# Transformer layer: linear attention, feed-forward network and layer normalisations

A Trainium2 kernel in raw Bass, and a series of changes to it. Each change is traced through the code, then its result is given.

The kernel handles 8 batches of 1024 rows as 16 groups of four 128-row tiles, and every compute engine runs the same sequence of steps from -2 to 15. In step `n` the groups `n + 2`, `n + 1`, `n`, `n - 1` and `n - 2` are at successive stages, from the transpose of `X` to the last normalisation. The tensor engine turns tiles and multiplies into PSUM banks, with operands split into `f32r` high and low parts for the attention product and the first feed-forward product. The activation engine squares, takes square roots and copies out of PSUM, while the vector and pool engines compute statistics, reciprocals and elementwise sums. Buffers such as `st3`, `rstd4` and `turn_ps` exist once, and counting semaphores raised by the instructions that write and read them order each reuse.

## The inputs

The reference program's inputs, by name, type and shape:

~~~text
L0_attn_x: float32 [8, 1024, 128]
L0_attn_Wq: float32 [128, 128]
L0_attn_bq: float32 [128]
L0_attn_Wk1: float32 [128, 128]
L0_attn_bk1: float32 [128]
L0_attn_Wk2: float32 [128, 128]
L0_attn_bk2: float32 [128]
L0_attn_Wv1: float32 [128, 128]
L0_attn_bv1: float32 [128]
L0_attn_Wv2: float32 [128, 128]
L0_attn_bv2: float32 [128]
L0_attn_g1: float32 [16]
L0_attn_g2: float32 [16]
L0_attn_g3: float32 [16]
L0_attn_g4: float32 [16]
L0_attn_ln_g: float32 [128]
L0_attn_ln_b: float32 [128]
L0_attn_Wo: float32 [128, 128]
L0_attn_bo: float32 [128]
L0_ffn_router_w: float32 [8, 128]
L0_ffn_router_b: float32 [8]
L0_ffn_w1: float32 [8, 128, 512]
L0_ffn_b1: float32 [8, 512]
L0_ffn_w2: float32 [8, 512, 128]
L0_ffn_b2: float32 [8, 128]
L0_ffn_gamma: float32 [128]
L0_ffn_beta: float32 [128]
~~~

## The kernel

This version passes the check below. Parts that the changes do not touch are left out, as marked.

~~~python
from contextlib import ExitStack
import concourse.bass as bass
from concourse import mybir
BATCHES, SEQ, C, HEADS, FF = 8, 1024, 128, 16, 512
HEAD = C // HEADS
EPS = 1e-5
TILE = 128
SEQ_TILES = SEQ // TILE
TILES = 4
GROUP = TILES * TILE
SEQ_GROUPS = SEQ // GROUP
GROUPS = BATCHES * SEQ_GROUPS
FCH = FF // 128
XW = C + 2
EARLY = 5
def build(nc, x, Wq, bq, Wk1, bk1, Wk2, bk2, Wv1, bv1, Wv2, bv2, g1, g2, g3, g4, ln_g, ln_b, Wo, bo,
          w1, b1, w2, b2, gamma, beta, out):
    f32 = mybir.dt.float32
    f32r = mybir.dt.float32r
    ALU = mybir.AluOpType
    ACT = mybir.ActivationFunctionType
    x_v = x.rearrange("b (p t) c -> b p t c", t=SEQ_TILES)
    out_v = out.rearrange("b (p t) c -> b p t c", t=SEQ_TILES)
    ctx = ExitStack()
    with ctx:
        def sb(name, shape, dt=f32):
            return ctx.enter_context(nc.sbuf_tensor(name, shape, dt))
        def bank(name):
            return ctx.enter_context(nc.psum_tensor(name, [128, 512], f32))
        def sem(name):
            return ctx.enter_context(nc.semaphore(name))
# ... lines 32 to 60 left out
        eps_col = sb("eps_col", [128, 1])
        warm = sb("warm", [128, 1])
        minus = sb("minus", [128, TILES])
        X = sb("X", [128, BATCHES, SEQ_TILES, XW])
        G_sb = sb("G_sb", [128, BATCHES, XW])
        E_sb = sb("E_sb", [128, 2, 128])
        V_sb = sb("V_sb", [128, 2, 128])
        S_sb = sb("S_sb", [128, 2, 128])
        gv = sb("gv", [128, 2, 128])
        T_sb = sb("T_sb", [128, 2, 128])
        S12 = sb("S12", [128, 128])
        S12g = sb("S12g", [128, 2, 128])
        M_half = sb("M_half", [128, 128])
        M_sb = sb("M_sb", [128, 128])
        PT_sb = sb("PT_sb", [128, XW])
        PQ_hi = sb("PQ_hi", [128, 512], f32r)
        PQ_lo = sb("PQ_lo", [128, 256], f32r)
        xT_hi = sb("xT_hi", [128, GROUP], f32r)
        xT_lo = sb("xT_lo", [128, GROUP], f32r)
        z_sq = sb("z_sq", [128, TILES, C])
        z_sum = sb("z_sum", [128, TILES])
        xu = [sb(f"xu{i}", [128, TILES, C]) for i in range(2)]
        std1 = sb("std1", [128, TILES])
        rstd1 = sb("rstd1", [128, TILES])
        st2 = sb("st2", [128, TILES // 2, 6])
        std2 = sb("std2", [128, TILES])
        rstd2 = sb("rstd2", [128, TILES])
        x1 = sb("x1", [128, TILES, C])
        x1T_hi = sb("x1T_hi", [128, GROUP], f32r)
        x1T_lo = sb("x1T_lo", [128, GROUP], f32r)
        x1b2 = [sb(f"x1b2{i}", [128, TILES, C]) for i in range(2)]
        x1beta = [sb(f"x1beta{i}", [128, TILES, C]) for i in range(2)]
        hT = sb("hT", [128, FCH, GROUP])
        st3 = sb("st3", [128, TILES // 2, 6])
        std3 = sb("std3", [128, TILES])
        rstd3 = sb("rstd3", [128, TILES])
        y2n = sb("y2n", [128, TILES, C])
        y2g = sb("y2g", [128, TILES, C])
        y3 = [sb(f"y3{i}", [128, TILES, C]) for i in range(2)]
        st4 = sb("st4", [128, TILES // 2, 6])
        std4 = sb("std4", [128, TILES])
        rstd4 = sb("rstd4", [128, TILES])
        mr4 = sb("mr4", [128, TILES])
        nb4 = sb("nb4", [128, TILES])
        res = [sb(f"res{i}", [128, TILES, C]) for i in range(2)]
        turn_ps = bank("turn_ps")
        z_ps = [bank("z_ps0"), bank("z_ps1")]
        up_ps = [bank("up_ps0"), bank("up_ps1"), bank("up_ps2")]
        down_ps = bank("down_ps")
        prep_ps = bank("prep_ps")
        last_ps = [down_ps[:, 0:2 * C], prep_ps[:, 0:2 * C]]
        vec_ps = z_ps[0][:, 0:67]
        late_ps = z_ps[1][:, 128:134]
        u_ps = z_ps[0][:, 128:256]
        zw_ps = z_ps[1][:, 0:128]
        kv_ps = z_ps[1][:, :].rearrange("p (j c) -> p j c", c=128)
        kv_loaded = sem("kv_loaded")
        bv_loaded = sem("bv_loaded")
        vec_loaded = sem("vec_loaded")
        vec_turned = sem("vec_turned")
        late_loaded = sem("late_loaded")
        late_turned = sem("late_turned")
        late_ready = sem("late_ready")
        PQfix_out = sem("PQfix_out")
        cols_ready = sem("cols_ready")
        bo_loaded = sem("bo_loaded")
        qo_loaded = sem("qo_loaded")
        ffn_rows = sem("ffn_rows")
        x_loaded = [sem(f"x_loaded{b}") for b in range(BATCHES)]
        res_free = [sem("res_free0"), sem("res_free1")]
        const_set = sem("const_set")
        consts = sem("consts")
        kv_turned = sem("kv_turned")
        o_turned = sem("o_turned")
        lnb_ready = sem("lnb_ready")
        WoT_ready = sem("WoT_ready")
        center_ready = sem("center_ready")
        A_ready = sem("A_ready")
        u_done = sem("u_done")
        zw_done = sem("zw_done")
        zw_ready = sem("zw_ready")
        nbv_ready = sem("nbv_ready")
        masks_ready = sem("masks_ready")
        AqT_ready = sem("AqT_ready")
        u_ready = sem("u_ready")
        gram_done = sem("gram_done")
        ev_done = sem("ev_done")
        s_done = sem("s_done")
        pt_done = sem("pt_done")
        p_done = sem("p_done")
        xT_done = sem("xT_done")
        z_done = sem("z_done")
        x1T_done = sem("x1T_done")
        up_done = sem("up_done")
        down_done = sem("down_done")
        G_out = sem("G_out")
        PT_out = sem("PT_out")
        PQhi_out = sem("PQhi_out")
        xThi_out = sem("xThi_out")
        sq_out = sem("sq_out")
        std1_out = sem("std1_out")
        std2_out = sem("std2_out")
        std3_out = sem("std3_out")
        std4_out = sem("std4_out")
        x1hi_out = sem("x1hi_out")
        relu_out = sem("relu_out")
        EV_out = sem("EV_out")
        S_out = sem("S_out")
        w1_split = sem("w1_split")
        x1lo_out = sem("x1lo_out")
        xTlo_out = sem("xTlo_out")
        PQlo_out = sem("PQlo_out")
        r1_out = sem("r1_out")
        y1_out = sem("y1_out")
        st2_out = sem("st2_out")
        r2_out = sem("r2_out")
        x1_out = sem("x1_out")
        y2_out = sem("y2_out")
        st3_out = sem("st3_out")
        r3_out = sem("r3_out")
        y2n_out = sem("y2n_out")
        st4_out = sem("st4_out")
        r4_out = sem("r4_out")
        mr4_out = sem("mr4_out")
        nb4_out = sem("nb4_out")
        res_out = sem("res_out")
        end_y2 = sem("end_y2")
        end_st3 = sem("end_st3")
        end_std3 = sem("end_std3")
        end_r3 = sem("end_r3")
        end_y2n = sem("end_y2n")
        end_y2g = [sem("end_y2g0"), sem("end_y2g1")]
        end_y3 = [sem("end_y30"), sem("end_y31")]
        end_st4 = sem("end_st4")
        end_std4 = sem("end_std4")
        end_r4 = sem("end_r4")
        end_res = sem("end_res")
        xu_out = sem("xu_out")
        m_step = sem("m_step")
        M_out = sem("M_out")
        x1b2_out = sem("x1b2_out")
        x1beta_out = sem("x1beta_out")
        y2g_out = sem("y2g_out")
        y3_out = sem("y3_out")
        def wait(eng, s, value):
            if isinstance(value, int) and value <= 0:
                return
            eng.wait_ge(s, value)
        def two(stats, k):
            return stats[:, :, k:6:3]
        def pairs(t, i):
            return t[:, 2 * i:2 * i + 2, :].rearrange("p t c -> p c t")
        def y1_tile(t):
            return z_ps[t // 2][:, t % 2 * 256 + C:t % 2 * 256 + 256]
        def y1_pairs(i):
            return z_ps[i][:, :].rearrange("p (t c) -> p c t", c=2 * C)[:, C:2 * C, :]
        def y2_tile(t):
            return down_ps[:, t * C:(t + 1) * C]
        def y2_pairs(i):
            return down_ps[:, 2 * i * C:(2 * i + 2) * C].rearrange("p (t c) -> p c t", c=C)
        def y2_last(h, t):
            return last_ps[h][:, t * C:(t + 1) * C]
        def row(v):
            return v.rearrange("(o c) -> o c", o=1)
        def spread(v):
            return v.rearrange("(o c) -> o c", o=1).to_broadcast([128, C])
        def gram_bank(b):
            return {1: up_ps[2], 2: up_ps[0], 3: up_ps[1], 4: up_ps[0]}.get(b, prep_ps)
        def ev_bank(b):
            return up_ps[2] if b == 1 else prep_ps
        def rows(t, n=TILES):
            return t.unsqueeze(1).to_broadcast([128, n, 128])
        def head_cols():
            return head_mask[:, :].rearrange("p (h j) -> p h j", j=HEAD).unsqueeze(1).to_broadcast([128, 4, HEADS, HEAD])
        def half_y3(eng, h):
            two_tiles, own = slice(2 * h, 2 * h + 2), (GROUPS - 1) % 2
            eng.wait_ge(end_y2n, h + 1)
            eng.tensor_tensor(y2g[:, two_tiles, :], y2n[:, two_tiles, :], rows(gamma_rows[:, :], 2), ALU.mult).then_inc(end_y2g[h], 1)
            eng.wait_ge(end_y2g[h], 1)
            eng.wait_ge(x1beta_out, GROUPS)
            eng.tensor_tensor(y3[own][:, two_tiles, :], y2g[:, two_tiles, :], x1beta[own][:, two_tiles, :], ALU.add).then_inc(end_y3[h], 1)
        def s_out(dve, b):
            wait(dve, EV_out, b + 1)
            wait(dve, s_done, b + 1)
            for j in range(2):
                last = dve.scalar_tensor_tensor(out=S_sb[:, j, :], in0=V_sb[:, 1 - j, :],
                                                scalar=cols[:, j:j + 1],
                                                in1=prep_ps[:, j * 128:(j + 1) * 128],
                                                op0=ALU.mult, op1=ALU.add)
            last.then_inc(S_out, 1)
# ... lines 251 to 267 left out
        class Step:
            def __init__(self, n):
                self.n, self.s = n, n % 2
                def has(k):
                    return 0 <= n + k < GROUPS
                self.cur, self.prev, self.prev2 = has(0), has(-1), has(-2)
                self.last = n == GROUPS - 1
                self.nxt, self.nxt2 = has(1), has(2)
                self.prep = n == -1 or (n != 0 and n % 2 == 0 and has(2))
                self.ready = 1 if n == 0 else self.prepared() if self.prep and n != -1 else None
                self.gram = n % 2 == 1 and has(3) and self.seq(3) >= EARLY
            def prepared(self):
                return self.n + 2 if self.n < 0 else self.seq(2)
            def seq(self, k):
                return (self.n + k) // SEQ_GROUPS
        def run_steps(body):
            for n in range(-2, GROUPS):
                body(Step(n))
        VECTORS = 16 * (4 + 3)
        LATE_VECTORS = 16 * 3
        FFN_ROWS = 16 * 5
# ... lines 289 to 291 left out
            def load_x(b):
                sp.dma_start(X[:, b, :, 0:C], x_v[b, :, :, :]).then_inc(x_loaded[b], 16)
# ... lines 294 to 300 left out
            def store(b):
                for g in range(1 if b == BATCHES - 1 else SEQ_GROUPS):
                    wait(sp, res_out, b * SEQ_GROUPS + (g + 1))
                    sp.dma_start(out_v[b, :, g * TILES:(g + 1) * TILES, :], res[g][:, :, :]).then_inc(res_free[g], 16)
# ... lines 305 to 313 left out
        def _(pool):
# ... lines 315 to 349 left out
            def result_bias(m):
                wait(pool, r4_out, m + 1)
                wait(pool, res_out, m)
                pool.tensor_tensor(mr4[:, :].rearrange("p (i t) -> p i t", t=2), two(st4, 1),
                                   rstd4[:, :].rearrange("p (i t) -> p i t", t=2), ALU.mult).then_inc(mr4_out, 1)
                wait(pool, mr4_out, m + 1)
                pool.tensor_tensor(nb4[:, :], mr4[:, :], minus[:, :], ALU.mult).then_inc(nb4_out, 1)
            def body(st):
                n, s = st.n, st.s
                if st.prep and st.n >= 0:
                    prepare(pool, st.prepared())
                    if st.prev2:
                        result_bias(n - 2)
                if st.prev and not st.last:
                    wait(pool, y2n_out, n)
                    pool.tensor_tensor(y2g[:, :, :], y2n[:, :, :], rows(gamma_rows[:, :]), ALU.mult).then_inc(y2g_out, 1)
# ... lines 366 to 368 left out
                    pool.tensor_tensor(y3[(s - 1) % 2][:, :, :], y2g[:, :, :], x1beta[(s - 1) % 2][:, :, :], ALU.add).then_inc(y3_out, 1)
                if st.prev2 and not st.prep:
                    result_bias(n - 2)
                if st.nxt2:
                    m = n + 2
                    b, g = st.seq(2), s
# ... lines 375 to 380 left out
                if st.n == -1:
                    prepare(pool, 1)
                if st.nxt:
                    m = n + 1
                    wait(pool, x1_out, m + 1)
# ... lines 386 to 394 left out
        def _(act):
# ... lines 396 to 406 left out
            def less_bv():
                act.wait_ge(bv_loaded, 16 * 2)
                act.activation(nbv_rows[:, 0, :], bv_rows[:, 1, :], ACT.Copy, scale=float(SEQ))
                act.activation(nbv_rows[:, 1, :], bv_rows[:, 0, :], ACT.Copy, scale=float(SEQ)).then_inc(nbv_ready, 1)
            def output_weights():
                act.wait_ge(consts, 2)
                act.wait_ge(late_ready, 1)
                act.activation(lnb_wide[:, :], ones[:, :], ACT.Copy, scale=cols[:, 4:5]).then_inc(lnb_ready, 1)
                act.wait_ge(o_turned, 1)
                act.activation(WoT[:, :], down_ps[:, 0:128], ACT.Copy).then_inc(WoT_ready, 1)
                act.activation(Wog[:, :], down_ps[:, 0:128], ACT.Copy, scale=cols[:, 3:4]).then_inc(WoT_ready, 1)
                act.wait_ge(zw_done, 1)
                act.activation(center[:, 1, :], zw_ps, ACT.Copy).then_inc(zw_ready, 1)
            def std(src, dst, done, scale):
                act.activation(dst[:, :], src, ACT.Sqrt, bias=eps_col[:, :], scale=scale).then_inc(done, 1)
            def squares(m):
                wait(act, r1_out, m)
                for t in range(TILES):
                    if t % 2 == 0:
                        wait(act, z_done, m * 2 + (t // 2 + 1))
                    act.activation(z_sq[:, t, :], z_ps[t // 2][:, t % 2 * 256:t % 2 * 256 + C], ACT.Square,
                                   accum_out=z_sum[:, t:t + 1]).then_inc(sq_out, 1)
                wait(act, sq_out, m * TILES + TILES)
                std(z_sum[:, :], std1, std1_out, 1.0 / C)
            def PT_copy(b):
                wait(act, pt_done, b + 1)
                wait(act, p_done, b)
                act.activation(PT_sb[:, :], prep_ps[:, 0:XW], ACT.Copy).then_inc(PT_out, 1)
            def PQ_upper(b):
                wait(act, p_done, b + 1)
                wait(act, z_done, b * (SEQ_GROUPS * 2))
                act.activation(PQ_hi[:, :], prep_ps[:, :], ACT.Copy).then_inc(PQhi_out, 1)
            def result(m, buf, q):
                wait(act, nb4_out, m + 1)
                wait(act, res_free[buf], 16 * (q + 1))
                for t in range(TILES):
                    last = act.activation(res[buf][:, t, :], y3[buf][:, t, :], ACT.Identity,
                                          scale=rstd4[:, t:t + 1], bias=nb4[:, t:t + 1])
                last.then_inc(res_out, 1)
            def xT_upper(m):
                wait(act, xT_done, m + 1)
                wait(act, z_done, m * 2)
                wait(act, xTlo_out, m)
                act.activation(xT_hi[:, :], turn_ps[:, :], ACT.Copy).then_inc(xThi_out, 1)
            def gram_out(b):
                wait(act, gram_done, b + 1)
                act.activation(G_sb[:, b, :], gram_bank(b)[:, 0:XW], ACT.Copy).then_inc(G_out, 1)
            def relu(st, k):
                n = st.n
                wait(act, up_done, n * FCH + (k + 1))
                act.activation(hT[:, k, :], up_ps[k % len(up_ps)][:, :], ACT.Relu, bias=cols[:, 5 + k:6 + k]).then_inc(relu_out, 1)
            def body(st):
                n, s = st.n, st.s
                if st.n == -2:
                    gram_out(0)
                    less_bv()
                    xT_upper(0)
                    output_weights()
                    gram_out(1)
                if st.prev:
                    wait(act, st3_out, n)
                    std(two(st3, 2), std3, std3_out, 1.0 / C)
                if st.nxt:
                    squares(n + 1)
                if st.cur:
                    if st.n == 0:
                        act.wait_ge(ffn_rows, FFN_ROWS)
                    relu(st, 0)
                    relu(st, 1)
                    relu(st, 2)
                    relu(st, 3)
                if st.nxt2 and st.n >= 0:
                    xT_upper(n + 2)
                if st.n == -1:
                    xT_upper(1)
                    gram_out(2)
                    gram_out(3)
                if st.nxt:
                    wait(act, st2_out, n + 2)
                    wait(act, r2_out, n + 1)
                    std(two(st2, 2), std2, std2_out, 1.0 / C)
                if st.prev2:
                    wait(act, st4_out, n - 1)
                    std(two(st4, 2), std4, std4_out, 1.0 / C)
                if st.prep:
                    PT_copy(st.prepared())
                if st.ready is not None:
                    PQ_upper(st.ready)
                if st.prev2:
                    result(n - 2, s % 2, st.seq(-2))
                if st.nxt:
                    m = n + 1
                    wait(act, x1T_done, m + 1)
                    wait(act, up_done, m * FCH)
                    wait(act, x1lo_out, m)
                    act.activation(x1T_hi[:, :], turn_ps[:, :], ACT.Copy).then_inc(x1hi_out, 1)
                if st.n == -1:
                    gram_out(4)
                if st.gram:
                    gram_out(st.seq(3))
            run_steps(body)
            def half_std(stats, dst, h, ready, done):
                act.wait_ge(ready, h + 1)
                act.activation(dst[:, 2 * h:2 * h + 2], stats[:, h, 2:6:3], ACT.Sqrt,
                               bias=eps_col[:, :], scale=1.0 / C).then_inc(done, 1)
            half_std(st3, std3, 0, end_st3, end_std3)
            act.wait_ge(st4_out, GROUPS - 1)
            std(two(st4, 2), std4, std4_out, 1.0 / C)
            half_std(st3, std3, 1, end_st3, end_std3)
            result(GROUPS - 2, GROUPS % 2, BATCHES - 1)
            half_std(st4, std4, 0, end_st4, end_std4)
            half_std(st4, std4, 1, end_st4, end_std4)
        @block.vector
        def _(dve):
            dve.wait_ge(consts, 2)
            dve.tensor_tensor(center[:, 0, :], center[:, 0, :], ident[:, :], ALU.add).then_inc(center_ready, 1)
            dve.wait_ge(kv_turned, 1)
            dve.tensor_tensor(A_kv[:, 0:2, :], kv_ps[:, 0:2, :], rows(ident[:, :], 2), ALU.add)
            dve.tensor_tensor(A_kv[:, 2, :], kv_ps[:, 0, :], ident[:, :], ALU.add)
            dve.tensor_tensor(A_kv[:, 3:5, :], kv_ps[:, 2:4, :], rows(ident[:, :], 2), ALU.add).then_inc(A_ready, 1)
            dve.wait_ge(vec_turned, 1)
            dve.tensor_copy(g_rows[:, :, :].rearrange("p i h -> p (i h)"), vec_ps[:, 3:67])
            dve.tensor_copy(cols[:, 0:3], vec_ps[:, 0:3]).then_inc(cols_ready, 1)
            def factors():
                dve.wait_ge(cols_ready, 1)
                dve.tensor_copy(AqT[:, C:C + 1], cols[:, 2:3])
                dve.wait_ge(late_turned, 1)
                dve.tensor_copy(cols[:, 3:9], late_ps).then_inc(late_ready, 1)
                dve.wait_ge(qo_loaded, 16 * 2)
                dve.tensor_tensor(AqT[:, 0:C], w_raw[:, 5, :], ident[:, :], ALU.add).then_inc(AqT_ready, 1)
            def u_row():
                dve.wait_ge(u_done, 1)
                dve.wait_ge(bo_loaded, 16)
                dve.tensor_tensor(u_rows[:, :], u_ps, bo_rows[:, :], ALU.add).then_inc(u_ready, 1)
            def stats(of_pair, st, done):
                for i in range(TILES // 2):
                    last = dve.bn_stats(st[:, i, :], of_pair(i))
                last.then_inc(done, 1)
            def normalize(dst, of_tile, st, rstd, done):
                for t in range(TILES):
                    last = dve.tensor_scalar(dst[:, t, :], of_tile(t), st[:, t // 2, 3 * (t % 2) + 1:3 * (t % 2) + 2],
                                             rstd[:, t:t + 1], ALU.subtract, ALU.mult)
                last.then_inc(done, 1)
            def split_w1():
                dve.wait_ge(ffn_rows, FFN_ROWS)
                dve.tensor_copy(w1_hi[:, :], w1_sb[:, :]).then_inc(w1_split, 1)
                dve.wait_ge(w1_split, 1)
                dve.tensor_tensor(w1_lo[:, :], w1_sb[:, :], w1_hi[:, :].bitcast(f32), ALU.subtract).then_inc(w1_split, 1)
            def xT_rest(m):
                wait(dve, xThi_out, m + 1)
                dve.tensor_tensor(xT_lo[:, :], turn_ps[:, :], xT_hi[:, :].bitcast(f32), ALU.subtract).then_inc(xTlo_out, 1)
            def PQ_rest(b):
                wait(dve, PQhi_out, b + 1)
                dve.tensor_tensor(PQ_lo[:, :], prep_ps[:, 0:256], PQ_hi[:, 0:256].bitcast(f32), ALU.subtract).then_inc(PQlo_out, 1)
                dve.tensor_tensor(PQ_hi[64:128, 256:512], prep_ps[64:128, 256:512],
                                  PQ_hi[64:128, 256:512].bitcast(f32), ALU.subtract).then_inc(PQfix_out, 1)
            def y3_stats(m, buf):
                wait(dve, y3_out, m + 1)
                wait(dve, mr4_out, m)
                stats(lambda i: pairs(y3[buf], i), st4, st4_out)
            def result_factors(m):
                wait(dve, std4_out, m + 1)
                wait(dve, res_out, m)
                dve.reciprocal(rstd4[:, :], std4[:, :]).then_inc(r4_out, 1)
            def result_bias_here(m):
                dve.wait_ge(r4_out, m + 1)
                dve.scalar_tensor_tensor(out=nb4[:, :].rearrange("p (i t) -> p i t", t=2), in0=two(st4, 1), scalar=-1.0,
                                         in1=rstd4[:, :].rearrange("p (i t) -> p i t", t=2),
                                         op0=ALU.mult, op1=ALU.mult).then_inc(nb4_out, 1)
            def add_y2(n, s):
                wait(dve, down_done, n + 1)
                wait(dve, x1b2_out, n + 1)
                dve.tensor_tensor(down_ps[:, :].rearrange("p (t c) -> p t c", c=C), down_ps[:, :].rearrange("p (t c) -> p t c", c=C),
                                  x1b2[s % 2][:, :, :], ALU.add).then_inc(y2_out, 1)
            def body(st):
                n, s = st.n, st.s
                if st.prev:
                    wait(dve, std3_out, n)
                    dve.reciprocal(rstd3[:, :], std3[:, :]).then_inc(r3_out, 1)
                    wait(dve, r3_out, n)
                    wait(dve, y2g_out, n - 1)
                    normalize(y2n, y2_tile, st3, rstd3, y2n_out)
                if st.prep:
                    b = st.prepared()
                    wait(dve, ev_done, b + 1)
                    wait(dve, s_done, b)
                    wait(dve, M_out, b * 2)
                    if b == 0:
                        dve.wait_ge(bv_loaded, 16 * 2)
                    dve.scalar_tensor_tensor(out=E_sb[:, :, :].rearrange("p j c -> p (j c)"),
                                             in0=bv_rows[:, 0:2, :].rearrange("p j c -> p (j c)"),
                                             scalar=G_sb[:, b, C:C + 1], in1=ev_bank(b)[:, 0:256],
                                             op0=ALU.mult, op1=ALU.add)
                    if b == 0:
                        dve.wait_ge(nbv_ready, 1)
                    dve.tensor_tensor(V_sb[:, :, :].rearrange("p j c -> p (j c)"), ev_bank(b)[:, 256:512],
                                      nbv_rows[:, :, :].rearrange("p j c -> p (j c)"), ALU.add).then_inc(EV_out, 1)
                if st.n == -2:
                    factors()
                if st.prev2:
                    y3_stats(n - 2, s % 2)
                if st.n == -1:
                    split_w1()
                if st.prep and st.n != -2:
                    s_out(dve, st.prepared())
                if st.n == -2:
                    prepare(dve, 0)
                    u_row()
                    xT_rest(0)
                    PQ_rest(0)
                if st.nxt:
                    m = n + 1
                    wait(dve, std1_out, m + 1)
                    dve.reciprocal(rstd1[:, :], std1[:, :]).then_inc(r1_out, 1)
                    wait(dve, r1_out, m + 1)
                    wait(dve, xu_out, m + 1)
                    for t in range(TILES):
                        last = dve.scalar_tensor_tensor(out=y1_tile(t), in0=y1_tile(t),
                                                        scalar=rstd1[:, t:t + 1], in1=xu[(s + 1) % 2][:, t, :],
                                                        op0=ALU.mult, op1=ALU.add)
                    last.then_inc(y1_out, 1)
                    wait(dve, y1_out, m + 1)
                    stats(y1_pairs, st2, st2_out)
                if st.nxt2 and st.n >= -1:
                    xT_rest(n + 2)
                if st.nxt:
                    m = n + 1
                    wait(dve, std2_out, m + 1)
                    dve.reciprocal(rstd2[:, :], std2[:, :]).then_inc(r2_out, 1)
                if st.prev2:
                    result_factors(n - 2)
                if st.nxt:
                    m = n + 1
                    wait(dve, r2_out, m + 1)
                    wait(dve, x1T_done, m)
                    wait(dve, x1beta_out, m)
                    normalize(x1, y1_tile, st2, rstd2, x1_out)
                if st.last:
                    wait(dve, y2n_out, n)
                    dve.tensor_tensor(y2g[:, :, :], y2n[:, :, :], rows(gamma_rows[:, :]), ALU.mult).then_inc(y2g_out, 1)
                    wait(dve, y2g_out, n)
                    wait(dve, res_out, n - 2)
                    dve.tensor_tensor(y3[(s - 1) % 2][:, :, :], y2g[:, :, :], x1beta[(s - 1) % 2][:, :, :], ALU.add).then_inc(y3_out, 1)
                if st.ready is not None and st.n >= 0:
                    PQ_rest(st.ready)
                if st.cur and st.nxt2:
                    add_y2(n, s)
                if st.cur and st.nxt2:
                    wait(dve, y2_out, n + 1)
                    stats(y2_pairs, st3, st3_out)
                if st.nxt:
                    m = n + 1
                    wait(dve, x1hi_out, m + 1)
                    wait(dve, up_done, m * FCH)
                    dve.tensor_tensor(x1T_lo[:, :], turn_ps[:, :], x1T_hi[:, :].bitcast(f32), ALU.subtract).then_inc(x1lo_out, 1)
                if st.cur and not st.nxt2 and not st.last:
                    add_y2(n, s)
                if st.cur and not st.nxt2 and not st.last:
                    wait(dve, y2_out, n + 1)
                    stats(y2_pairs, st3, st3_out)
            run_steps(body)
            half = [slice(0, 2), slice(2, 4)]
            own = (GROUPS - 1) % 2
            def half_y2(h):
                dve.wait_ge(down_done, GROUPS + h)
                dve.wait_ge(x1b2_out, GROUPS)
                own_ps = last_ps[h].rearrange("p (t c) -> p t c", c=C)
                dve.tensor_tensor(own_ps, own_ps,
                                  x1b2[own][:, half[h], :], ALU.add).then_inc(end_y2, 1)
                dve.wait_ge(end_y2, h + 1)
                dve.bn_stats(st3[:, h, :], last_ps[h].rearrange("p (t c) -> p c t", c=C)).then_inc(end_st3, 1)
            def half_y2n(h):
                dve.wait_ge(end_std3, h + 1)
                dve.reciprocal(rstd3[:, half[h]], std3[:, half[h]]).then_inc(end_r3, 1)
                dve.wait_ge(end_r3, h + 1)
                half_normalize(y2n, lambda t: y2_last(h, t % 2), st3, rstd3, h, end_y2n)
            def half_normalize(dst, of_tile, st, rstd, h, done):
                for t in range(2 * h, 2 * h + 2):
                    last = dve.tensor_scalar(dst[:, t, :], of_tile(t), st[:, h, 3 * (t % 2) + 1:3 * (t % 2) + 2],
                                             rstd[:, t:t + 1], ALU.subtract, ALU.mult)
                last.then_inc(done, 1)
            def half_st4(h):
                dve.wait_ge(end_y3[h], 1)
                dve.wait_ge(nb4_out, GROUPS - 1)
                dve.bn_stats(st4[:, h, :], pairs(y3[own], h)).then_inc(end_st4, 1)
            def half_res(h):
                dve.wait_ge(end_std4, h + 1)
                dve.wait_ge(res_out, GROUPS - 1)
                dve.reciprocal(rstd4[:, half[h]], std4[:, half[h]]).then_inc(end_r4, 1)
                dve.wait_ge(end_r4, h + 1)
                dve.wait_ge(res_free[own], 16 * BATCHES)
                half_normalize(res[own], lambda t: y3[own][:, t, :], st4, rstd4, h, end_res)
            half_y2(0)
            y3_stats(GROUPS - 2, 1 - own)
            half_y2(1)
            result_factors(GROUPS - 2)
            result_bias_here(GROUPS - 2)
            half_y2n(0)
            half_y2n(1)
            half_y3(dve, 1)
            half_st4(0)
            half_st4(1)
            half_res(0)
            half_res(1)
        @block.tensor
        def _(pe):
            def mm(o, lhsT, rhs, start=True, stop=True):
                return pe.matmul(o, lhsT, rhs, start=start, stop=stop)
            def keep_warm(times):
                for _ in range(times):
                    mm(down_ps[:, 0:128], ident[:, :], ident[:, :])
            def turn_kv():
                pe.wait_ge(kv_loaded, 16 * 4)
                for i in range(4):
                    last = pe.transpose(kv_ps[:, i, :], w_raw[:, i, :], ident[:, :])
                last.then_inc(kv_turned, 1)
            def turn_o():
                pe.wait_ge(qo_loaded, 16 * 2)
                pe.transpose(down_ps[:, 0:128], w_raw[:, 4, :], ident[:, :]).then_inc(o_turned, 1)
            def turn_vectors():
                pe.wait_ge(vec_loaded, VECTORS)
                pe.transpose(vec_ps[:, 0:3], vec_rows[:, :], ident[0:3, 0:3])
                mm(vec_ps[:, 3:67], scale_row[:, :], g_row[:, :, :].rearrange("p i h -> p (i h)")).then_inc(vec_turned, 1)
            def turn_late():
                pe.wait_ge(late_loaded, LATE_VECTORS)
                pe.transpose(late_ps, late_rows[:, :], ident[0:6, 0:6]).then_inc(late_turned, 1)
            def output_rows():
                pe.wait_ge(lnb_ready, 1)
                pe.wait_ge(WoT_ready, 2)
                mm(u_ps, lnb_wide[:, :], WoT[:, :]).then_inc(u_done, 1)
                pe.wait_ge(center_ready, 1)
                mm(zw_ps, center[:, 0, :], Wog[:, :]).then_inc(zw_done, 1)
            def gram(b, tiles):
                pe.wait_ge(x_loaded[b], 16)
                if b == 4:
                    pe.wait_ge(G_out, 3)
                if b >= EARLY:
                    pe.wait_ge(PQfix_out, b)
                for t in tiles:
                    last = mm(gram_bank(b)[:, 0:XW], X[:, b, t, 0:C], X[:, b, t, :],
                              start=(t == 0), stop=(t == SEQ_TILES - 1))
                if tiles[-1] == SEQ_TILES - 1:
                    last.then_inc(gram_done, 1)
            def up(n, k):
                if n == 0:
                    pe.wait_ge(w1_split, 2)
                    pe.wait_ge(G_out, EARLY)
                wait(pe, x1hi_out, n + 1)
                if k >= len(up_ps):
                    wait(pe, relu_out, n * FCH + (k - len(up_ps) + 1))
                part = slice(k * 128, (k + 1) * 128)
                mm(up_ps[k % len(up_ps)][:, :], w1_hi[:, part], x1T_hi[:, :], start=True, stop=False)
                mm(up_ps[k % len(up_ps)][:, :], w1_lo[:, part], x1T_hi[:, :], start=False, stop=False)
                wait(pe, x1lo_out, n + 1)
                mm(up_ps[k % len(up_ps)][:, :], w1_hi[:, part], x1T_lo[:, :], start=False, stop=True).then_inc(up_done, 1)
            def gram_av(b):
                wait(pe, G_out, b + 1)
                mm(ev_bank(b)[:, 0:256], G_sb[:, b, 0:C], A_kv[:, 0:2, :].rearrange("p j c -> p (j c)"))
                mm(ev_bank(b)[:, 256:512], G_sb[:, b, C:C + 1].to_broadcast([128, 128]),
                   A_kv[:, 1:3, :].rearrange("p j c -> p (j c)")).then_inc(ev_done, 1)
            def attention_matrix(b):
                wait(pe, M_out, (b + 1) * 2)
                pe.wait_ge(AqT_ready, 1)
                mm(prep_ps[:, 0:XW], M_sb[:, :], AqT[:, :], start=True, stop=False)
                mm(prep_ps[:, C:C + 1], S12g[:, 1, :], ones[:, 0:1], start=False, stop=True).then_inc(pt_done, 1)
            def centered(b):
                if b == 0:
                    pe.wait_ge(zw_ready, 1)
                wait(pe, PT_out, b + 1)
                both = center[:, :, :].rearrange("p j c -> p (j c)")
                mm(prep_ps[:, 0:256], PT_sb[:, 0:C], both)
                mm(prep_ps[:, 256:512], PT_sb[:, C:C + 1].to_broadcast([128, 128]), both).then_inc(p_done, 1)
            def ak_e(b):
                wait(pe, EV_out, b + 1)
                for j in range(2):
                    last = mm(prep_ps[:, j * 128:(j + 1) * 128], A_kv[:, 3 + j, :], E_sb[:, j, :])
                last.then_inc(s_done, 1)
            def turn_x1(m, more):
                wait(pe, x1_out, m + 1)
                wait(pe, xTlo_out, m + 2 if more else m + 1)
                for t in range(TILES):
                    last = pe.transpose(turn_ps[:, t * TILE:(t + 1) * TILE], x1[:, t, :], ident[:, :])
                last.then_inc(x1T_done, 1)
            def product(m, b, middle=None):
# ... lines 791 to 793 left out
                for t in range(TILES):
# ... lines 795 to 802 left out
                    if t % 2 == 1:
                        last.then_inc(z_done, 1)
                    if t == 1 and middle is not None:
                        middle()
            def turn_x(m):
                b, g = m // SEQ_GROUPS, m % SEQ_GROUPS
                pe.wait_ge(x_loaded[b], 16)
                wait(pe, x1lo_out, m - 1)
                for t in range(TILES):
                    last = pe.transpose(turn_ps[:, t * TILE:(t + 1) * TILE], X[:, b, g * TILES + t, 0:C], ident[:, :])
                last.then_inc(xT_done, 1)
            def body(st):
# ... lines 815 to 834 left out
                if st.n == -1:
# ... lines 836 to 846 left out
                    return
                if st.nxt:
                    product(n + 1, st.seq(1), (lambda: gram_av(st.prepared())) if st.prep else None)
                if st.cur:
                    up(n, 0)
                if st.prep:
                    ak_e(st.prepared())
                if st.cur:
                    up(n, 1)
                    up(n, 2)
                    up(n, 3)
                if st.nxt2:
                    turn_x(n + 2)
                if st.cur:
                    wait(pe, y2n_out, n)
                    for t in range(TILES):
                        to = last_ps[t // 2][:, t % 2 * C:(t % 2 + 1) * C] if st.last else down_ps[:, t * C:(t + 1) * C]
                        if t == 3 and st.nxt and not st.nxt2:
                            turn_x1(n + 1, False)
                        if t == 2 and st.prep:
                            attention_matrix(st.prepared())
                        for k in range(FCH):
                            if t == 2 and k == 2 and st.prep:
                                centered(st.prepared())
                            if t == 0:
                                wait(pe, relu_out, n * FCH + (k + 1))
                            last = mm(to, hT[:, k, t * TILE:(t + 1) * TILE], w2_sb[:, k, :],
                                      start=(k == 0), stop=(k == FCH - 1))
                        if t == 1 and st.last:
                            last.then_inc(down_done, 1)
                    last.then_inc(down_done, 1)
                if st.gram:
                    gram(st.seq(3), range(0, SEQ_TILES // 2))
                    turn_x1(n + 1, True)
                    gram(st.seq(3), range(SEQ_TILES // 2, SEQ_TILES))
                elif st.nxt and st.nxt2:
                    turn_x1(n + 1, True)
            run_steps(body)
_ATTN = ['x', 'Wq', 'bq', 'Wk1', 'bk1', 'Wk2', 'bk2', 'Wv1', 'bv1', 'Wv2', 'bv2', 'g1', 'g2', 'g3', 'g4',
         'ln_g', 'ln_b', 'Wo', 'bo']
_FFN = ['w1', 'b1', 'w2', 'b2', 'gamma', 'beta']
_INS = ['L0_attn_' + n for n in _ATTN] + ['L0_ffn_' + n for n in _FFN]
def kernel(**inputs):
# ... lines 890 to 895 left out
    for name in _INS:
        a = _np.ascontiguousarray(inputs[name])
        arrays[f"in_{name}"] = a
        args.append(nc.dram_tensor(f"in_{name}", a.shape, _mybir.dt.from_np(a.dtype), kind="ExternalInput").ap())
    out = nc.dram_tensor("out_0", (BATCHES, SEQ, C), _mybir.dt.float32, kind="ExternalOutput").ap()
# ... lines 901 to 904 left out
~~~

## The check

Each version is built for the chip and then run in the instruction-level simulator with its race detector on. The run must end, and the outputs must be finite and agree with the reference within bounds. A version can fail by a data race (a PSUM bank conflict among them), a semaphore race, a deadlock, NaN or inf, wrong values, a read of memory that it has not written, or a refusal by the build. The simulator fills memory that was never written with NaN and refuses most reads of bytes that still belong to an earlier tile.

## Change 1, to the kernel above

~~~diff
--- before.py
+++ after.py
@@ -121,6 +121,7 @@
         late_loaded = sem("late_loaded")
         late_turned = sem("late_turned")
         late_ready = sem("late_ready")
+        PQrow_out = sem("PQrow_out")
         PQfix_out = sem("PQfix_out")
         cols_ready = sem("cols_ready")
         bo_loaded = sem("bo_loaded")
@@ -475,8 +476,9 @@
                     relu(st, 1)
                     relu(st, 2)
                     relu(st, 3)
-                if st.nxt2 and st.n >= 0:
-                    xT_upper(n + 2)
+                if st.prev2:
+                    wait(act, st4_out, n - 1)
+                    std(two(st4, 2), std4, std4_out, 1.0 / C)
                 if st.n == -1:
                     xT_upper(1)
                     gram_out(2)
@@ -485,9 +487,8 @@
                     wait(act, st2_out, n + 2)
                     wait(act, r2_out, n + 1)
                     std(two(st2, 2), std2, std2_out, 1.0 / C)
-                if st.prev2:
-                    wait(act, st4_out, n - 1)
-                    std(two(st4, 2), std4, std4_out, 1.0 / C)
+                if st.nxt2 and st.n >= 0:
+                    xT_upper(n + 2)
                 if st.prep:
                     PT_copy(st.prepared())
                 if st.ready is not None:
@@ -627,16 +628,14 @@
                     last.then_inc(y1_out, 1)
                     wait(dve, y1_out, m + 1)
                     stats(y1_pairs, st2, st2_out)
+                if st.prev2:
+                    result_factors(n - 2)
                 if st.nxt2 and st.n >= -1:
                     xT_rest(n + 2)
                 if st.nxt:
                     m = n + 1
                     wait(dve, std2_out, m + 1)
                     dve.reciprocal(rstd2[:, :], std2[:, :]).then_inc(r2_out, 1)
-                if st.prev2:
-                    result_factors(n - 2)
-                if st.nxt:
-                    m = n + 1
                     wait(dve, r2_out, m + 1)
                     wait(dve, x1T_done, m)
                     wait(dve, x1beta_out, m)
@@ -651,7 +650,7 @@
                     PQ_rest(st.ready)
                 if st.cur and st.nxt2:
                     add_y2(n, s)
-                if st.cur and st.nxt2:
+                if st.cur and not st.prep and st.nxt2:
                     wait(dve, y2_out, n + 1)
                     stats(y2_pairs, st3, st3_out)
                 if st.nxt:
@@ -661,7 +660,7 @@
                     dve.tensor_tensor(x1T_lo[:, :], turn_ps[:, :], x1T_hi[:, :].bitcast(f32), ALU.subtract).then_inc(x1lo_out, 1)
                 if st.cur and not st.nxt2 and not st.last:
                     add_y2(n, s)
-                if st.cur and not st.nxt2 and not st.last:
+                if st.cur and (st.prep or not st.nxt2) and not st.last:
                     wait(dve, y2_out, n + 1)
                     stats(y2_pairs, st3, st3_out)
             run_steps(body)
~~~

The change adds semaphore `PQrow_out`, moves both `std` calls ahead of `xT_upper` on the activation engine and `result_factors` ahead of `xT_rest` on the vector engine, and delays the `st3` statistics in `st.prep` steps. Two things are to be checked: whether the new orders of `act` and `dve` leave no circular wait, and whether the two guards raise `st3_out` exactly once per group before the last.

In step `n`, `act` now issues `std(two(st4, 2), std4, ...)`, `std(two(st2, 2), std2, ...)`, then `xT_upper(n + 2)`. The first waits for `st4_out` at n-1, raised by `y3_stats(n - 2)`; the second for `st2_out` at n+2, raised by `stats(y1_pairs, st2, st2_out)`. Both `dve` lines precede `result_factors(n - 2)`, `xT_rest(n + 2)` and the `rstd2` reciprocal, which wait for `std4_out`, `xThi_out` and `std2_out`. `xT_upper` needs `xTlo_out` at n+2, from the previous step, and `turn_x(n + 2)`, which follows `up(n, 3)`, whose relus `act` issues earlier. These waits all point backwards, and the diff gives `PQrow_out` neither wait nor increment.

For steps 0 to 15, `st.nxt2` holds through 13 and `st.prep` at 2, 4, 6, 8, 10, 12. The first guard admits 0, 1, 3, 5, 7, 9, 11, 13; the second admits the six `st.prep` steps and 14. That makes 15 disjoint increments, step `n` raising `st3_out` to n+1.

The delayed statistics follow `x1T_lo`, but `act` next waits for `st3_out` in step n+1, so nothing in step `n` needs them sooner, and the `y2n_out` wait of step n+1 holds the next feed-forward write of `down_ps` behind them.

Verdict: it passes the check.

Result: the version passed the check.

## Change 2, to the kernel above

~~~diff
--- before.py
+++ after.py
@@ -661,7 +661,7 @@
                     dve.tensor_tensor(x1T_lo[:, :], turn_ps[:, :], x1T_hi[:, :].bitcast(f32), ALU.subtract).then_inc(x1lo_out, 1)
                 if st.cur and not st.nxt2 and not st.last:
                     add_y2(n, s)
-                if st.cur and not st.nxt2 and not st.last:
+                if st.cur and (st.prep or not st.nxt2) and not st.last:
                     wait(dve, y2_out, n + 1)
                     stats(y2_pairs, st3, st3_out)
             run_steps(body)
~~~

The change widens the guard of the later `stats(y2_pairs, st3, st3_out)` call so that it also admits steps with `st.prep`. Two things are to be checked: whether `st3_out` rises exactly once per group across the two guarded calls, and whether no write to `st3` can overlap the activation engine's read of it for `std3`.

The earlier `stats(y2_pairs, st3, st3_out)` keeps `if st.cur and st.nxt2:`, which admits steps 0 to 13. The widened guard admits the `st.prep` steps 2, 4, 6, 8, 10, 12 and step 14. Six steps therefore pass both guards, and `st3_out` rises 21 times instead of 15.

In step 2 the first call takes `st3_out` from 2 to 3, which already satisfies `wait(act, st3_out, n)` of step 3, so the `std3` read is not ordered against the second call.

The second call also writes `st3` over the first call's write on the same queue. Its only wait is `y2_out` at 3, raised by `add_y2` before either call. The `x1T_lo` line between them waits for `x1hi_out` and `up_done`, and neither follows from the first call's `st3_out`. Nothing orders the two `bn_stats` writes, which is a data race in step 2. It is met before the surplus count, which first matters in step 4, where `act` passes its wait at 4 without group 3's statistics.

Verdict: it fails with a data race.

Result: the version failed with a data race.

~~~text
RaceCondition: Single-core race (core 0)
WRITE(st3) without proper synchronization with prior op WRITE(st3) which is DVE instruction #113, but this WRITE is only synchronized with DVE instructions through #112.
Prior Instruction I-1399 : DVE BNStats wait:S[y2_out]>=3 out=[dt.float32@st3_set:[[12, 128], [1, 6]]] in=[dt.float32@down_ps_set:[[512, 128], [1, 128], [128, 2]]] 
Current Instruction I-1405 : DVE BNStats wait:S[y2_out]>=3 out=[dt.float32@st3_set:[[12, 128], [1, 6]]] in=[dt.float32@down_ps_set:[[512, 128], [1, 128], [128, 2]]] 
~~~

## Change 3, to the kernel above

~~~diff
--- before.py
+++ after.py
@@ -627,6 +627,8 @@
                     last.then_inc(y1_out, 1)
                     wait(dve, y1_out, m + 1)
                     stats(y1_pairs, st2, st2_out)
+                if st.prev2:
+                    result_factors(n - 2)
                 if st.nxt2 and st.n >= -1:
                     xT_rest(n + 2)
                 if st.nxt:
~~~

The change inserts a call of `result_factors(n - 2)` before `xT_rest` in the vector engine's step body and leaves the call after the `rstd2` reciprocal in place. Two things are to be checked: whether `r4_out` rises exactly once per group, as the wait in `result_bias` counts it, and whether every write of `rstd4` is ordered against the reads in `result_bias` and `result`.

`result_factors(m)` ends in `dve.reciprocal(rstd4[:, :], std4[:, :]).then_inc(r4_out, 1)`. With both calls under `st.prev2`, each step from 2 to 15 runs it twice for the same group. In step 2 `r4_out` goes to 1 and then 2, while `result_bias(0)` counts 1 and `result_bias(1)` counts 2.

For `m` = 0 each call waits only for `std4_out` at 1, as `res_out` at 0 is skipped. Between the calls, `xT_rest` waits for `xThi_out` and the `rstd2` line for `std2_out`. On `act`, `xT_upper` and the `std2` root both precede the `std4` root, so neither wait can follow the first reciprocal. No line waits for `r4_out` on `dve` there.

The second write of `rstd4` is thus unordered against the first: a data race in step 2. The pool's read in `result_bias(0)`, let through at count 1, is unordered against it too, but needs the first write beforehand. The surplus count bites in step 3, where `result_bias(1)` passes its `r4_out` wait without group 1's factors.

Verdict: it fails with a data race.

Result: the version failed with a data race.

~~~text
RaceCondition: Single-core race (core 0)
WRITE(rstd4) without proper synchronization with prior op WRITE(rstd4) which is DVE instruction #103, but this WRITE is only synchronized with DVE instructions through #102.
Prior Instruction I-1380 : DVE Reciprocal wait:S[std4_out]>=1 out=[dt.float32@rstd4_set:[[4, 128], [1, 4]]] in=[dt.float32@std4_set:[[4, 128], [1, 4]]]  update:S[r4_out]++1
Current Instruction I-1386 : DVE Reciprocal wait:S[std4_out]>=1 out=[dt.float32@rstd4_set:[[4, 128], [1, 4]]] in=[dt.float32@std4_set:[[4, 128], [1, 4]]]  update:S[r4_out]++1
~~~
